# A change to a kernel

A Trainium2 kernel in raw Bass. Each change is traced through the code before it is run; then its result is given, and at the end why.

## The inputs

The reference program's inputs, by name, type and shape:

~~~text
L0_attn_x: float32 [16, 512, 256]
L0_attn_Wq: float32 [256, 256]
L0_attn_Wkv_short: float32 [256, 512]
L0_attn_Wkv_long: float32 [256, 512]
L0_attn_Wo: float32 [256, 256]
L0_attn_mix_weight: float32 []
L0_attn_decay_factor: float32 []
L0_ffn_wf: float32 [256, 256]
L0_ffn_uf: float32 [256, 256]
L0_ffn_bf: float32 [256]
L0_ffn_wi: float32 [256, 256]
L0_ffn_ui: float32 [256, 256]
L0_ffn_bi: float32 [256]
L0_ffn_wc: float32 [256, 256]
L0_ffn_uc: float32 [256, 256]
L0_ffn_bc: float32 [256]
L0_ffn_wo: float32 [256, 256]
L0_ffn_uo: float32 [256, 256]
L0_ffn_bo: float32 [256]
L0_ffn_in_c: float32 [256]
~~~

## The kernel

This version passes the check below. Parts that the changes do not touch are left out, as marked.

~~~python
import concourse.bass as bass
from concourse import mybir
from concourse.alu_op_type import AluOpType as ALU
from contextlib import ExitStack
F32 = mybir.dt.float32
F32R = mybir.dt.float32r
BF16 = mybir.dt.bfloat16
ACT = mybir.ActivationFunctionType
B, L, H = 16, 512, 256
P = 128
NH = 16
HD = H // NH
TC = L // P
KC = H // P
GH = 4
GATES = 3
UNITS = 2 * NH // GH
SLOTS = UNITS * TC
RING = 4
AHEAD = 8
SCALE = 0.25
LEAD = 3
BACK = 4
EPS = 1e-5
BIAS_ROW = 3 * HD
NB = 2 * (TC - 1) + 1
MAX_ROW = BIAS_ROW + NB
ROWS = MAX_ROW + 2
HALF = P // 2
TINY = 2.0 ** -20
VW = HD + 1
VHALF = 8 * VW + HD - 1
TASKS = {0: ("v", 2, 0), 3: ("v", 3, 0), 4: ("ot", 0, -1), 7: ("ot", 1, -1), 8: ("xt", 0, 1), 11: ("xt", 1, 1),
         12: ("kq", 0, 1), 15: ("kq", 1, 1), 16: ("kq", 2, 1), 19: ("wo", 0, -1), 20: ("wo", 1, -1),
         23: ("v", 0, 1), 24: ("v", 1, 1), 27: ("kq", 3, 1), 28: ("kq", 4, 1), 31: ("kq", 5, 1),
         2: ("pvt", UNITS - 1, -1)}
TASKS |= {4 * u + 6: ("pvt", u, 0) for u in range(UNITS - 1)}
TASKS |= {4 * u - 3: ("shift", u, 0) for u in range(1, UNITS)} | {SLOTS - 3: ("shift", 0, 1)}
NORM_SLOT = 25
COUNT = {"v": 4, "ot": 2, "wo": 2, "xt": 2, "kq": 6, "pvt": UNITS, "shift": UNITS}
def exists(b):
    return not isinstance(b, int) or 0 <= b < B
def wait(eng, sem, b, per, k):
    value = b * per + k
    if isinstance(value, int) and value <= 0:
        return
    eng.wait_ge(sem, value)
def bodies(body):
    for b in range(-1, B + 1):
        body(b)
def unit_of(b, u):
    return (b, u) if u < UNITS else (b + 1, u - UNITS)
def attention_phase(nc, shared, x, x1, Wq, Wks, Wkl, Wo, mix, decay, wx, uc, gate_bias, wo, uo, bo, in_c, ident, tri, eye, qrows, krows, kab):
    ctx = ExitStack()
    with ctx:
        sb = lambda n, s, d=F32: ctx.enter_context(nc.sbuf_tensor(n, s, d))
        pb = lambda n, s: ctx.enter_context(nc.psum_tensor(n, s, F32))
        sem = lambda n: ctx.enter_context(nc.semaphore(n))
        w_hi, w_lo = sb("w_hi", [P, 4, KC, H], F32R), sb("w_lo", [P, 4, KC, H], F32R)
        wv_hi, wv_lo = sb("wv_hi", [P, KC, 2, 2, P], F32R), sb("wv_lo", [P, KC, 2, 2, P], F32R)
        x_in, probs, id_sb, x1_stored = shared.x_step, shared.probs, shared.ident, shared.x1_stored
        x_res = sb("x_res", [P, TC, H])
        xt_h, xt_l = sb("xt_h", [P, KC, L], F32R), sb("xt_l", [P, KC, L], F32R)
        kq_h, kq_l = sb("kq_h", [P, 3, 2, L], F32R), sb("kq_l", [P, 3, 2, L], F32R)
        k_op = [sb(f"k_op{i}", [P, GH // 2, L], F32R) for i in range(RING)]
        q_op = [sb(f"q_op{i}", [P, GH // 2, L], F32R) for i in range(RING)]
        vals = sb("vals", [P, TC, 2, 2, VHALF])
        maxes = sb("maxes", [P, 2, 2, GH // 2, TC])
        shift_rows = sb("shift_rows", [GH * TC, 2, P], F32R)
        pv_sb = sb("pv_sb", [P, 2, L])
        rden = sb("rden", [P, 2, TC, GH])
        o_att = [sb(f"o_att{a}", [P, TC, NH, HD]) for a in range(2)]
        o_sum = sb("o_sum", [P, TC, H])
        ot_h, ot_l = sb("ot_h", [P, KC, L], F32R), sb("ot_l", [P, KC, L], F32R)
        res = sb("res", [P, TC, H])
        stats, mv = sb("stats", [P, TC, 6]), sb("mv", [P, TC, 2])
        veps, rstd, nmr = (sb(n, [P, TC]) for n in ("veps", "rstd", "nmr"))
        consts = sb("consts", [P, 3, TC])
        tri_sb, tri_b = sb("tri_sb", [P, 2, 2, P]), sb("tri_b", [P, 2, 2, P], BF16)
        eye_sb, eye_b = sb("eye_sb", [P, HALF]), sb("eye_b", [P, HALF], BF16)
        small = sb("small", [P, 16])
        MIX, DECAY, EXPM, DENOM, LONG, SHORT, C, ABS, FAR, NEAR, LAM, INV, SIGN, R = (small[:, i:i + 1] for i in range(14))
        TMP = small[:, 14:15]
        kab_sb = sb("kab_sb", [ROWS - BIAS_ROW, 4])
        NR = ROWS - BIAS_ROW
        stage = probs[:, :, :, :].rearrange("p a h n -> p (a h n)")
        st_q = stage[:, 0:512].rearrange("p (k n) -> p k n", k=KC)
        st_kv = [stage[:, 512 + 1024 * a:1536 + 1024 * a].rearrange("p (k n) -> p k n", k=KC) for a in range(2)]
        st_o = stage[:, 2560:3072].rearrange("p (k n) -> p k n", k=KC)
        rows_in = o_sum[:, :, :].rearrange("p t n -> p (t n)")
        rows_tmp = res[:, :, :].rearrange("p t n -> p (t n)")
        rows_out = ot_h[:, :, :].rearrange("p k n -> p (k n)")
        rows_h = ot_l[:, :, :].rearrange("p k n -> p (k n)")
        b_ps = [pb(f"b_ps{i}", [P, 2, L]) for i in range(2)]
        a_ps = [pb(f"a_ps{i}", [P, L]) for i in range(2)]
        pv_ps = pb("pv_ps", [P, L])
        work = pb("work", [P, L])
        const_in, rows_set, setup, ones_set, exp_mix = map(sem, ("const_in", "rows_set", "setup", "ones_set", "exp_mix"))
        x_loaded, res_loaded = map(sem, ("x_loaded", "res_loaded"))
        k_loaded = [sem(f"k_loaded{i}") for i in range(RING)]
        q_loaded = [sem(f"q_loaded{i}") for i in range(RING)]
        shift_loaded = [sem(f"shift_loaded{i}") for i in range(2)]
        full = {n: sem(f"{n}_full") for n in COUNT}
        b_full, a_full, pv_full = map(sem, ("b_full", "a_full", "pv_full"))
        a_reduced, exp_done, pv_copied = map(sem, ("a_reduced", "exp_done", "pv_copied"))
        xt_hi, kq_hi, ot_hi = map(sem, ("xt_hi", "kq_hi", "ot_hi"))
        rden_done, osum_done, bn_done, mv_done = map(sem, ("rden_done", "osum_done", "bn_done", "mv_done"))
        ln_step, normed = map(sem, ("ln_step", "normed"))
        done = {n: sem(f"{n}_done") for n in COUNT}
        w_hi_done, w_lo_done, rows_made, scales = map(sem, ("w_hi_done", "w_lo_done", "rows_made", "scales"))
        N_ROWS, N_SCALES, N_SETUP = 4, 13, 2
        weights = [(w_hi[:, 0, :, :], w_lo[:, 0, :, :], st_q, 1.0),
                   (w_hi[:, 1, :, :], w_lo[:, 1, :, :], st_kv[0][:, :, 0:H], 1.0),
                   (w_hi[:, 2, :, :], w_lo[:, 2, :, :], st_kv[1][:, :, 0:H], INV)]
        weights += [(wv_hi[:, k, :, a, :], wv_lo[:, k, :, a, :], st_kv[a][:, k, H:2 * H].rearrange("p (f n) -> p f n", f=2),
# ... lines 116 to 119 left out
        def _(sp):
# ... lines 121 to 128 left out
            for i in range(RING):
                for at in (0, HALF):
                    copy_words(q_op[i][at + BIAS_ROW:at + MAX_ROW, :, :],
                               rows_h[0:NB, 0:L].unsqueeze(1).to_broadcast([NB, GH // 2, L])).then_inc(rows_set, 16)
                    copy_words(k_op[i][at + BIAS_ROW:at + ROWS, :, :],
                               rows_out[0:NR, i % 2 * L:(i % 2 + 1) * L].unsqueeze(1).to_broadcast([NR, GH // 2, L])).then_inc(rows_set, 16)
            def load_rows(dst, h, part, half, pos, order, s):
                at = pos + HD * h
                for r, src in enumerate(order):
                    to = HALF * (h % 2) + HD * r
                    copy_words(dst[to:to + HD, h // 2, :], src[at:at + HD, part, half, :]).then_inc(s, 16)
            def projected(b, n):
                if isinstance(b, int):
                    wait(sp, done["kq"], b, 6, n)
            def load_k(b, u, h):
                if exists(b):
                    g, att = u // 2, u % 2
                    if h == 0:
                        projected(b, 3 * (g // 2) + 2 * att + 1)
                        wait(sp, b_full, b, 2 * SLOTS, 8 * (u - RING + 1))
                    load_rows(k_op[u % RING], h, 2 * att, g // 2, 64 * (g % 2), (kq_h, kq_l, kq_h), k_loaded[u % RING])
            def load_q(b, g, h):
                if exists(b):
                    if h == 0:
                        projected(b, 3 * (g // 2) + 2)
                        wait(sp, b_full, b, 2 * SLOTS, 2 * (8 * g - 14))
                    load_rows(q_op[g], h, 1, g // 2, 64 * (g % 2), (kq_h, kq_h, kq_l), q_loaded[g])
            def body(b):
                for s in range(SLOTS):
                    first = isinstance(b, int) and b == -1
                    if s % 4 == 0 and not (first and s == 20) or first and s == 18:
                        for h in range(GH):
                            load_k(*unit_of(b, (s + 3) // 4 + 3), h)
                    if s % 8 == 2:
                        bb, u = unit_of(b, (s + 14) // 4)
                        for h in range(GH):
                            load_q(bb, u // 2, h)
                    if s in TASKS and TASKS[s][0] == "shift":
                        _, u, off = TASKS[s]
                        bb = b + off
                        if exists(bb):
                            wait(sp, done["shift"], bb, UNITS, u + 1)
                            row = MAX_ROW + u % 2
                            copy_words(q_op[u // 2][row:row + HALF + 1:HALF, :, :].rearrange("r h (t n) -> r (h t) n", n=P),
                                       shift_rows[:, u % 2, :]).then_inc(shift_loaded[u % 2], 16)
            bodies(body)
            sp.wait_ge(full["xt"], 2 * B)
            sp.wait_ge(x1_stored, 16 + 16 * (B - 1))
            sp.dma_start(x_in[:, :, :], x1[0].rearrange("(c p) n -> p c n", p=P)).then_inc(shared.x_in, 16)
            sp.wait_ge(pv_full, B * SLOTS)
            for g, w in enumerate((wo, uo)):
                sp.dma_start(shared.stage_o[:, g, :, :], w.rearrange("(k p) n -> p k n", p=P)).then_inc(shared.output_in, 16)
# ... lines 181 to 188 left out
        def _(pool):
# ... lines 190 to 193 left out
            def body(b):
                bb = b - 1
                if exists(bb):
                    wait(pool, done["pvt"], bb, UNITS, UNITS)
                    pool.tensor_tensor(o_sum[:, :, :], o_att[0][:, :, :, :].rearrange("p t h d -> p t (h d)"),
                                       o_att[1][:, :, :, :].rearrange("p t h d -> p t (h d)"), ALU.add).then_inc(osum_done, 1)
                    wait(pool, mv_done, bb, TC, TC)
                    pool.tensor_tensor(veps[:, :], mv[:, :, 1], consts[:, 0, :], ALU.add).then_inc(ln_step, 1)
                    wait(pool, ln_step, bb, 4, 3 + 1)
                    pool.tensor_tensor(rstd[:, :], veps[:, :], consts[:, 1, :], ALU.pow).then_inc(ln_step, 1)
                    pool.tensor_tensor(nmr[:, :], mv[:, :, 0], consts[:, 2, :], ALU.mult).then_inc(ln_step, 1)
                    wait(pool, ln_step, bb, 4, 3 + 3)
                    pool.tensor_tensor(nmr[:, :], nmr[:, :], rstd[:, :], ALU.mult).then_inc(ln_step, 1)
            bodies(body)
        @block.scalar
        def _(act):
            act.dma_start(x_in[:, :, :], x[0].rearrange("(t p) n -> p t n", p=P)).then_inc(x_loaded, 16)
            act.wait_ge(const_in, 12 * 16)
            act.activation(EXPM, MIX, ACT.Exp, scale=-1.0).then_inc(exp_mix, 1)
            act.wait_ge(scales, N_SCALES)
            for hi, _, value, factor in weights:
                act.activation(hi, value, ACT.Copy, scale=factor).then_inc(w_hi_done, 1)
            def exp_pair(b, s, hp):
                wait(act, b_full, b, 2 * SLOTS, 2 * s + hp + 1)
                wait(act, pv_full, b, SLOTS, s - 1)
                act.activation(probs[:, s % 2, 2 * hp:2 * hp + 2, :], b_ps[hp][:, :, :], ACT.Exp,
                               scale=LAM if s // 4 % 2 else 1.0).then_inc(exp_done, 1)
            def part_or_values(b, s):
                if s not in TASKS or not exists(b + TASKS[s][2]):
                    return
                kind, n, off = TASKS[s]
                bb = b + off
                if kind in ("xt", "kq", "ot"):
                    dst, ready, scale = {"xt": (xt_h[:, n % 2, :], xt_hi, 1.0), "ot": (ot_h[:, n % 2, :], ot_hi, 1.0),
                                         "kq": (kq_h[:, n % 3, n // 3, :], kq_hi, SCALE if n % 3 == 1 else 1.0)}[kind]
                    wait(act, full[kind], bb, COUNT[kind], n + 1)
                    act.activation(dst, work[:, :], ACT.Copy, scale=scale).then_inc(ready, 1)
                if kind == "v":
                    wait(act, full["v"], bb, 4, n + 1)
                    if n == 2:
                        wait(act, pv_full, bb, SLOTS, 0)
                    for j in range(2):
                        src = work[:, 256 * j:256 * j + 256].rearrange("p (a h d) -> p a h d", a=2, d=HD)
                        dst = vals[:, 2 * (n % 2) + j, n // 2, :, 0:8 * VW].rearrange("p a (h e) -> p a h e", e=VW)[:, :, :, 0:HD]
                        act.activation(dst, src, ACT.Copy).then_inc(done["v"], 1)
            def body(b):
                for s in range(SLOTS):
                    if s == 1 and exists(b) and exists(b + 1):
                        act.dma_start(x_in[:, :, :], x[b + 1].rearrange("(t p) n -> p t n", p=P)).then_inc(x_loaded, 16)
                    if s == 21 and exists(b):
                        wait(act, done["wo"], b, 2, 0)
                        act.dma_start(x_res[:, :, :], x[b].rearrange("(t p) n -> p t n", p=P)).then_inc(res_loaded, 16)
                    if exists(b):
                        exp_pair(b, s, 0)
                    part_or_values(b, s)
                    if exists(b):
                        exp_pair(b, s, 1)
                    if 0 <= s - NORM_SLOT < TC and exists(b - 1):
                        t = s - NORM_SLOT
                        wait(act, ln_step, b - 1, 4, 3 + 4)
                        act.activation(res[:, t, :], res[:, t, :], ACT.Identity, bias=nmr[:, t:t + 1],
                                       scale=rstd[:, t:t + 1]).then_inc(normed, 1)
                        if t == TC - 1:
                            wait(act, normed, b - 1, TC, TC)
                            act.dma_start(x1[b - 1].rearrange("(t p) n -> p t n", p=P), res[:, :, :]).then_inc(x1_stored, 16)
                    if s % 4 == 0:
                        bb, u = (b, s // 4 - 1) if s else (b - 1, UNITS - 1)
                        if exists(bb):
                            wait(act, pv_full, bb, SLOTS, 4 * u + 4)
                            act.activation(pv_sb[:, u % 2, :], pv_ps[:, :], ACT.Copy).then_inc(pv_copied, 1)
            bodies(body)
        @block.vector
        def _(dve):
            made = {rows_made: 0, scales: 0}
            def step(count, *instructions):
                for i in instructions:
                    i.then_inc(count, 1)
                made[count] += len(instructions)
                dve.wait_ge(count, made[count])
# ... lines 273 to 287 left out
            def rows_of_bias():
                step(rows_made, dve.tensor_scalar(rows_out[0:NR, L:2 * L], rows_in[0:NR, L:2 * L], kab_sb[:, 2:3], None, ALU.mult),
                     dve.tensor_copy(rows_out[0:NR, 0:L], rows_in[0:NR, 0:L]),
                     dve.tensor_copy(rows_h[0:NB, 0:L], rows_tmp[0:NB, 0:L]),
                     dve.memset(TMP, 0.0))
                assert made[rows_made] == N_ROWS
# ... lines 294 to 297 left out
            def weights_rest(pieces):
                for n in pieces:
                    hi, lo, value, factor = weights[n]
                    dve.wait_ge(w_hi_done, n + 1)
                    dve.scalar_tensor_tensor(lo, value, factor, hi.bitcast(F32), ALU.mult, ALU.subtract).then_inc(w_lo_done, 1)
            weights_rest(range(3))
            def rest(dst, hi, sem_hi, kind, bb, n, scale):
                wait(dve, sem_hi, bb, COUNT[kind], n + 1)
                dve.scalar_tensor_tensor(dst, work[:, :], scale, hi.bitcast(F32), ALU.mult, ALU.subtract).then_inc(done[kind], 1)
            def body(b):
                for s in range(SLOTS):
                    if isinstance(b, int) and b == -1 and s == 12:
                        rows_of_bias()
                    if isinstance(b, int) and b == -1 and s == 13:
                        weights_rest(range(3, len(weights)))
                        dve.tensor_scalar(tri_b[:, :, :, :], tri_sb[:, :, :, :], R, None, ALU.mult).then_inc(setup, 1)
                        dve.tensor_copy(eye_b[:, :], eye_sb[:, :]).then_inc(setup, 1)
                    if s == 22 and exists(b - 1):
                        wait(dve, bn_done, b - 1, TC, TC)
                    bb, u = unit_of(b, (s + AHEAD) // 4)
                    def reduce(h, bb=bb, u=u, s=s):
                        if exists(bb):
                            wait(dve, a_full, bb, 16 * UNITS, 16 * u + 4 * (s % 4) + h + 1)
                            dve.reduce_max(maxes[:, u % 2, h % 2, h // 2, s % 4:s % 4 + 1], a_ps[h % 2][:, :],
                                           mybir.AxisListType.X).then_inc(a_reduced, 1)
                    before = 2 if s in TASKS and TASKS[s][0] == "pvt" else 3
                    for h in range(before):
                        reduce(h)
                    if s in TASKS and exists(b + TASKS[s][2]):
                        kind, n, off = TASKS[s]
                        bb = b + off
                        if kind == "xt":
                            rest(xt_l[:, n, :], xt_h[:, n, :], xt_hi, kind, bb, n, 1.0)
                        if kind == "kq":
                            rest(kq_l[:, n % 3, n // 3, :], kq_h[:, n % 3, n // 3, :], kq_hi, kind, bb, n, SCALE if n % 3 == 1 else 1.0)
                        if kind == "ot":
                            rest(ot_l[:, n, :], ot_h[:, n, :], ot_hi, kind, bb, n, 1.0)
                        if kind == "shift":
                            wait(dve, full["shift"], bb, UNITS, n + 1)
                            wait(dve, shift_loaded[n % 2], bb, 16 * UNITS // 2, 16 * (n // 2))
                            dve.tensor_scalar(shift_rows[:, n % 2, :], work[0:GH * TC, 0:P], -1.0, None, ALU.mult).then_inc(done["shift"], 1)
                        if kind == "pvt":
                            g, att = n // 2, n % 2
                            o = work[:, :].rearrange("p (t h e) -> p t h e", t=TC, h=GH)
                            wait(dve, full["pvt"], bb, UNITS, n + 1)
                            dve.reciprocal(rden[:, att, :, :], o[:, :, :, HD]).then_inc(rden_done, 1)
                            wait(dve, rden_done, bb, UNITS, n + 1)
                            if n < 2:
                                wait(dve, osum_done, bb, 1, 0)
                            dve.tensor_tensor(o_att[att][:, :, GH * g:GH * g + GH, :], o[:, :, :, 0:HD],
                                              rden[:, att, :, :].unsqueeze(3).to_broadcast([P, TC, GH, HD]),
                                              ALU.mult).then_inc(done["pvt"], 1)
                        if kind == "wo":
                            wait(dve, full["wo"], bb, 2, n + 1)
                            wait(dve, res_loaded, bb, 16, 16)
                            wait(dve, x1_stored, bb, 16, 16)
                            r = res[:, 2 * n:2 * n + 2, :]
                            dve.tensor_tensor(r, work[:, :].rearrange("p (t n) -> p t n", t=2), x_res[:, 2 * n:2 * n + 2, :],
                                              ALU.add).then_inc(done["wo"], 1)
                            wait(dve, done["wo"], bb, 2, n + 1)
                            for j in range(2):
                                dve.bn_stats(stats[:, 2 * n + j, :], res[:, 2 * n + j, :]).then_inc(bn_done, 1)
                    for h in range(before, GH):
                        reduce(h)
                    if s == 22 and exists(b - 1):
                        for t in range(TC):
                            dve.bn_aggr(mv[:, t, :], stats[:, t, :]).then_inc(mv_done, 1)
            bodies(body)
        @block.tensor
        def _(pe):
            pe.wait_ge(const_in, 12 * 16)
            def three(out, lhs, rhs):
                last = None
                pairs = [(k, a, c) for k in range(KC) for a, c in ((0, 0), (1, 0), (0, 1))]
                for i, (k, a, c) in enumerate(pairs):
                    last = pe.matmul(out, lhs(a, k), rhs(c, k), start=(i == 0), stop=(i == len(pairs) - 1))
                return last
            def diagonal(bank, which, h, chunk, last):
                at = HALF * (h % 2)
                for half in range(2):
                    yield pe.matmul(bank[:, P * chunk + HALF * half:P * chunk + HALF * half + HALF], tri_b[at:at + HALF, which, half, :],
                                    eye_b[at:at + HALF, :], start=False, stop=last and half == 1)
            def score_pair(b, s, hp):
                u, c = s // 4, s % 4
                q, k = q_op[u // 2], k_op[u % RING]
                if c == 0 and hp == 0:
                    wait(pe, shift_loaded[u % 2], b, 16 * UNITS // 2, 16 * (u // 2 + 1))
                wait(pe, exp_done, b, 2 * SLOTS, 2 * s + hp - 1)
                rows = MAX_ROW + 1 + u % 2
                for j in range(2):
                    last = pe.matmul(b_ps[hp][:, j, :], k[HALF * j:HALF * j + rows, hp, P * c:P * c + P], q[HALF * j:HALF * j + rows, hp, :],
                                     start=True, stop=u % 2 == 0)
                if u % 2:
                    for pair in zip(*(diagonal(b_ps[hp][:, j, :], 1, j, c, True) for j in range(2))):
                        last = pair[1]
                last.then_inc(b_full, 1)
            def score_for_max(b, s, h):
                bb, u = unit_of(b, (s + AHEAD) // 4)
                c = s % 4
                if not exists(bb):
                    return
                q, k = q_op[u // 2], k_op[u % RING]
                if c == 0 and h == 0:
                    wait(pe, k_loaded[u % RING], bb, 384, 192 * (u // RING + 1))
                    wait(pe, q_loaded[u // 2], bb, 192, 192)
                    if isinstance(bb, int) and bb == 0 and u == 0:
                        pe.wait_ge(rows_set, 16 * 4 * RING)
                        pe.wait_ge(setup, N_SETUP)
                        pe.wait_ge(ones_set, 1)
                wait(pe, a_reduced, bb, 16 * UNITS, 16 * u + 4 * c + h - 1)
                at = HALF * (h % 2)
                last = pe.matmul(a_ps[h % 2][:, :], q[at:at + MAX_ROW, h // 2, P * c:P * c + P], k[at:at + MAX_ROW, h // 2, :],
                                 start=True, stop=u % 2 == 0)
                if u % 2:
                    for last in diagonal(a_ps[h % 2][:, :], 0, h, c, True):
                        pass
                last.then_inc(a_full, 1)
            def weigh(b, s):
                u, c = s // 4, s % 4
                g, att = u // 2, u % 2
                wait(pe, exp_done, b, 2 * SLOTS, 2 * s + 2)
                if c == 0:
                    wait(pe, pv_copied, b, UNITS, u)
                    if u in (0, UNITS // 2):
                        wait(pe, done["v"], b, 8, 4 if u == 0 else 8)
                for h in range(GH):
                    at = VW * (GH * (g % 2) + h)
                    last = pe.matmul(pv_ps[32 * h:32 * h + 32, :], vals[:, c, g // 2, att, at:at + 32], probs[:, s % 2, h, :],
                                     start=(c == 0), stop=(c == TC - 1))
                last.then_inc(pv_full, 1)
            def work_task(b, s):
                kind, n, off = TASKS[s]
                bb = b + off
                if not exists(bb):
                    return
                for back in range(1, SLOTS + 1):
                    at, ob = (s - back, b) if s >= back else (s - back + SLOTS, b - 1)
                    if isinstance(ob, int) and ob < -1:
                        break
                    if at in TASKS and exists(ob + TASKS[at][2]):
                        k0, n0, off0 = TASKS[at]
                        per, m = (8, 2 * n0 + 2) if k0 == "v" else (COUNT[k0], n0 + 1)
                        wait(pe, done[k0], ob + off0, per, m)
                        break
                if kind == "xt":
                    wait(pe, x_loaded, bb, 16, 16)
                    for t in range(TC):
                        last = pe.transpose(work[:, P * t:P * t + P], x_in[:, t, P * n:P * n + P], id_sb[:, :])
                if kind == "kq":
                    w, half = (1, 0, 2)[n % 3], n // 3
                    if isinstance(bb, int) and bb == 0 and n == 0:
                        pe.wait_ge(w_lo_done, 3)
                    wait(pe, done["xt"], bb, 2, 2)
                    last = three(work[:, :], lambda a, k: (w_hi, w_lo)[a][:, w, k, P * half:P * half + P],
                                 lambda a, k: (xt_h, xt_l)[a][:, k, :])
                if kind == "v":
                    wait(pe, done["xt"], bb, 2, 2)
                    if isinstance(bb, int) and bb == 0 and n == 0:
                        pe.wait_ge(w_lo_done, len(weights))
                    for j in range(2):
                        t = 2 * (n % 2) + j
                        last = three(work[:, 256 * j:256 * j + 256], lambda a, k: (xt_h, xt_l)[a][:, k, P * t:P * t + P],
                                     lambda a, k: (wv_hi, wv_lo)[a][:, k, n // 2, :, :])
                if kind == "ot":
                    wait(pe, osum_done, bb, 1, 1)
                    for t in range(TC):
                        last = pe.transpose(work[:, P * t:P * t + P], o_sum[:, t, P * n:P * n + P], id_sb[:, :])
                if kind == "wo":
                    wait(pe, done["ot"], bb, 2, 2)
                    for j in range(2):
                        t = 2 * n + j
                        last = three(work[:, 256 * j:256 * j + 256], lambda a, k: (ot_h, ot_l)[a][:, k, P * t:P * t + P],
                                     lambda a, k: (w_hi, w_lo)[a][:, 3, k, :])
                if kind == "pvt":
                    wait(pe, pv_copied, bb, UNITS, n + 1)
                    for t in range(TC):
                        last = pe.transpose(work[:, P * t:P * t + P], pv_sb[:, n % 2, P * t:P * t + P], id_sb[:, :])
                if kind == "shift":
                    wait(pe, a_reduced, bb, 16 * UNITS, 16 * n + 16)
                    last = pe.transpose(work[0:GH * TC, 0:P], maxes[:, n % 2, :, :, :].rearrange("p a h t -> p (a h t)"), id_sb[:, :])
                last.then_inc(full[kind], 1)
            def body(b):
                for s in range(SLOTS):
                    if exists(b):
                        score_pair(b, s, 0)
                    score_for_max(b, s, 0)
                    score_for_max(b, s, 1)
                    if s in TASKS:
                        work_task(b, s)
                    if exists(b):
                        score_pair(b, s, 1)
                    score_for_max(b, s, 2)
                    score_for_max(b, s, 3)
                    bb, ss = (b, s - 1) if s else (b - 1, SLOTS - 1)
                    if exists(bb):
                        weigh(bb, ss)
            bodies(body)
class Shared:
    def __init__(self, nc, ctx):
        sb = lambda n, s: ctx.enter_context(nc.sbuf_tensor(n, s, F32))
        sem = lambda n: ctx.enter_context(nc.semaphore(n))
        self.ident = sb("ident_sb", [P, P])
        self.x_step = sb("x_step", [P, TC, H])
        self.bias_in, self.c_in, self.bo_row = sb("bias_in", [P, GATES, KC]), sb("c_in", [P, KC]), sb("bo_row", [P, H])
        self.probs = sb("probs", [P, 2, GH, L])
        stage = self.probs[:, :, :, :].rearrange("p a h n -> p (a h n)")
        self.stage_w = stage[:, 0:1536].rearrange("p (g k n) -> p g k n", g=GATES, k=KC)
        self.stage_u = stage[:, 1536:3072].rearrange("p (g k n) -> p g k n", g=GATES, k=KC)
        self.stage_o = stage[:, 3072:4096].rearrange("p (g k n) -> p g k n", g=2, k=KC)
        self.x1_stored, self.x_in, self.output_in, self.wx_in, self.uc_in, self.params_in = map(
            sem, ("x1_stored", "x_step_in", "output_in", "wx_in", "uc_in", "params_in"))
def recurrence_phase(nc, shared, x1, out):
    T = B
    ctx = ExitStack()
    with ctx:
        sb = lambda n, s, d=F32: ctx.enter_context(nc.sbuf_tensor(n, s, d))
        pb = lambda n, s: ctx.enter_context(nc.psum_tensor(n, s, F32))
        sem = lambda n: ctx.enter_context(nc.semaphore(n))
# ... lines 516 to 528 left out
        consts, fence = sb("consts2", [P, 3, TC]), sb("fence", [P, 1])
        gate_ps = [pb(f"gate_ps{i}", [P, L]) for i in range(GATES * KC)]
        work = [pb(f"work2_{i}", [P, L]) for i in range(2)]
        w_hi, w_lo, biased, state_set, state_hi_set, xs_full, xs_hi, xs_lo = map(sem, (
            "w2_hi_done", "w2_lo_done", "biased", "state_set", "state_hi_set", "xs_full", "xs_hi", "xs_lo"))
# ... lines 534 to 545 left out
        def rounds(eng, round_of_steps):
            round_of_steps(0, True, False)
            with eng.Fori(1, T // BACK - 1) as r:
                round_of_steps(r, False, False)
            round_of_steps(T // BACK - 1, False, True)
        @block.sync
        def _(sp):
            sp.wait_ge(shared.x1_stored, 16 + 16 * B)
            for t in range(BACK):
                sp.dma_start(x_back[:, t, :, :], tokens(x1[t])).then_inc(in_back[t], 16)
            for t in range(T):
                if t + BACK < T:
                    sp.wait_ge(sum_done, t + 1)
                    sp.dma_start(x_back[:, t % BACK, :, :], tokens(x1[t + BACK])).then_inc(in_back[t % BACK], 16)
                sp.wait_ge(normed, TC * (t + 1))
                sp.dma_start(tokens(out[t]), summed[:, t % BACK, :, :]).then_inc(stored[t % BACK], 16)
            for i in range(BACK):
                sp.wait_ge(stored[i], 16 * T // BACK)
        @block.gpsimd
        def _(pool):
# ... lines 566 to 570 left out
            def add_state(t):
                pool.tensor_tensor(hpre[:, t, 1:TC, :], hpre[:, t, 1:TC, :], c_out[:, 1:TC, :], ALU.add).then_inc(pool_added, 1)
            def scales(r, i, first):
                t = r * BACK + i
                if not first:
                    pool.wait_ge(normed, t * TC - (BACK - 1) * TC)
                pool.wait_ge(mv_done, t * TC + TC)
                pool.tensor_tensor(veps[:, i, :], mv[:, i, :, 1], consts[:, 0, :], ALU.add).then_inc(ln_step, 1)
                pool.wait_ge(ln_step, t * 4 + 3 + 1)
                pool.tensor_tensor(rstd[:, i, :], veps[:, i, :], consts[:, 1, :], ALU.pow).then_inc(ln_step, 1)
                pool.tensor_tensor(nmr[:, i, :], mv[:, i, :, 0], consts[:, 2, :], ALU.mult).then_inc(ln_step, 1)
                pool.wait_ge(ln_step, t * 4 + 3 + 3)
                pool.tensor_tensor(nmr[:, i, :], nmr[:, i, :], rstd[:, i, :], ALU.mult).then_inc(ln_step, 1)
            def round_of_steps(r, first, last):
                for i in range(BACK):
                    if i + LEAD < BACK or not last:
                        add_state(r * BACK + i + LEAD)
                    scales(r, i, first)
# ... lines 589 to 592 left out
        def _(act):
            def weight_hi(n):
                loaded, loads, hi, _, value, factor = pieces[n]
                act.wait_ge(loaded, 16 * loads)
                act.activation(hi, value, ACT.Copy, scale=factor).then_inc(w_hi, 1)
            def gate(t, n):
                k, g = n // GATES, n % GATES
                act.wait_ge(gate_full, t * 6 + n + 1)
                act.activation(act_out[:, k, g, :], gate_ps[n][:, :], ACT.Tanh, bias=bias[:, g, k:k + 1],
                               scale=0.5 if g < 2 else 1.0).then_inc(gate_done, 1)
            def state_hi(t, k):
                act.wait_ge(s_done, t * 2 + k + 1)
                act.activation(s_h[:, k, :], state[:, k, :], ACT.Copy).then_inc(s_hi, 1)
            def step_hi(t, k):
                act.wait_ge(xs_full, t * 2 + k + 1)
                act.activation(xt_h[:, k, :], work[k][:, :], ACT.Copy).then_inc(xs_hi, 1)
            def keep_hpre(t):
                act.wait_ge(hp_full, t * 2 + 1)
                act.activation(hpre[:, t, 0:2, :], work[0][:, :].rearrange("p (c n) -> p c n", c=2), ACT.Copy).then_inc(hp_done, 1)
            def load_step(t):
                act.dma_start(x_step[:, :, :], tokens(x1[t])).then_inc(x_in, 16)
# ... lines 614 to 639 left out
            with act.Fori(0, T - 3) as t:
                step(t, True, True, True)
            step(T - 3, True, True, False)
            step(T - 2, True, False, False)
            step(T - 1, False, False, False)
            def tanh_out(t):
                act.wait_ge(pool_added, t + 1)
                act.wait_ge(dve_added, t + 1)
                act.activation(hpre[:, t, :, :], hpre[:, t, :, :], ACT.Tanh).then_inc(tanh_done, 1)
            def normalise(r, i):
                t = r * BACK + i
                act.wait_ge(ln_step, t * 4 + 3 + 4)
                for c in range(TC):
                    act.activation(summed[:, i, c, :], summed[:, i, c, :], ACT.Identity, bias=nmr[:, i, c:c + 1],
                                   scale=rstd[:, i, c:c + 1]).then_inc(normed, 1)
            def round_of_steps(r, first, last):
                for i in range(BACK):
                    if i + LEAD < BACK or not last:
                        tanh_out(r * BACK + i + LEAD)
                    normalise(r, i)
# ... lines 660 to 663 left out
        def _(dve):
            def weight_lo(n):
                _, _, hi, lo, value, factor = pieces[n]
                dve.wait_ge(w_hi, n + 1)
                dve.scalar_tensor_tensor(lo, value, factor, hi.bitcast(F32), ALU.mult, ALU.subtract).then_inc(w_lo, 1)
            def step_lo(t, k):
                dve.wait_ge(xs_hi, t * 2 + k + 1)
                dve.tensor_tensor(xt_l[:, k, :], work[k][:, :], xt_h[:, k, :].bitcast(F32), ALU.subtract).then_inc(xs_lo, 1)
            def keep_hpre(t):
                dve.wait_ge(hp_full, t * 2 + 2)
                dve.tensor_copy(hpre[:, t, 2:4, :], work[1][:, :].rearrange("p (c n) -> p c n", c=2)).then_inc(hp_done, 1)
            def keep_state(t, k):
                dve.wait_ge(gate_done, t * 6 + 3 * k + 1)
                dve.scalar_tensor_tensor(keep[:, k, :], act_out[:, k, 0, :], 1.0, state[:, k, :], ALU.add, ALU.mult).then_inc(kept, 1)
            def add_gain(t, k):
                dve.wait_ge(gate_done, t * 6 + 3 * k + 3)
                dve.scalar_tensor_tensor(gain[:, k, :], act_out[:, k, 1, :], 1.0, act_out[:, k, 2, :], ALU.add, ALU.mult).then_inc(gained, 1)
                dve.wait_ge(kept, t * 2 + k + 1)
                dve.wait_ge(gained, t * 2 + k + 1)
                dve.scalar_tensor_tensor(state[:, k, :], keep[:, k, :], 0.5, gain[:, k, :], ALU.mult, ALU.add).then_inc(s_done, 1)
            def state_lo(t, k):
                dve.wait_ge(s_hi, t * 2 + k + 1)
                dve.tensor_tensor(s_l[:, k, :], state[:, k, :], s_h[:, k, :].bitcast(F32), ALU.subtract).then_inc(s_lo, 1)
# ... lines 687 to 707 left out
            def step(t, more, further):
                keep_state(t, 0)
                add_gain(t, 0)
                keep_state(t, 1)
                state_lo(t, 0)
                add_gain(t, 1)
                state_lo(t, 1)
                if more:
                    keep_hpre(t + 1)
                if further:
                    step_lo(t + 2, 0)
                    step_lo(t + 2, 1)
            with dve.Fori(0, T - 2) as t:
                step(t, True, True)
            step(T - 2, True, False)
            step(T - 1, False, False)
            for i in range(2):
# ... lines 725 to 729 left out
            def add_state(t):
                dve.tensor_tensor(hpre[:, t, 0, :], hpre[:, t, 0, :], c_out[:, 0, :], ALU.add).then_inc(dve_added, 1)
            def add_x(r, i, first):
                t = r * BACK + i
                dve.wait_ge(tanh_done, t + 1)
                dve.wait_ge(in_back[i], r * 16 + 16)
                if not first:
                    dve.wait_ge(stored[i], r * 16)
                dve.tensor_tensor(summed[:, i, :, :], x_back[:, i, :, :], hpre[:, t, :, :], ALU.add).then_inc(sum_done, 1)
            def round_of_steps(r, first, last):
                for i in range(BACK):
# ... lines 741 to 744 left out
                    if i + 1 < BACK:
                        add_x(r, i + 1, first)
                    elif not last:
                        add_x(r + 1, 0, False)
                    if i + LEAD < BACK or not last:
                        add_state(t + LEAD)
                    if not first:
                        dve.wait_ge(ln_step, t * 4 - (BACK - 1) * 4 + 3)
                    dve.wait_ge(bn_done, t * TC + TC)
# ... lines 754 to 756 left out
            for t in range(LEAD):
                add_state(t)
            add_x(0, 0, True)
            rounds(dve, round_of_steps)
        @block.tensor
        def _(pe):
            parts = [(0, 0), (1, 0), (0, 1)]
            def transpose_step(t, first):
                pe.wait_ge(x_in, t * 16 + 16)
                for k in range(KC):
                    if not first:
                        pe.wait_ge(hp_done, t * 2)
                    for c in range(TC):
                        last = pe.transpose(work[k][:, P * c:P * c + P], x_step[:, c, P * k:P * k + P], id_sb[:, :])
                    last.then_inc(xs_full, 1)
            def tokens_by(i, lhs, w, done):
                for j in range(2):
                    c = 2 * i + j
                    terms = [(k, a, d) for k in range(KC) for a, d in parts]
                    for m, (k, a, d) in enumerate(terms):
                        last = pe.matmul(work[i][:, H * j:H * j + H], lhs[a][:, k, P * c:P * c + P], (wo_h, wo_l)[d][:, w, k, :],
                                         start=(m == 0), stop=(m == len(terms) - 1))
                last.then_inc(done, 1)
            def gates_of(n, k, lhs, rhs, start, stop):
                g, mc = n % GATES, n // GATES
                for m, (a, d) in enumerate(parts):
                    last = pe.matmul(gate_ps[n][:, :], lhs[a][:, g, k, P * mc:P * mc + P], rhs[d][:, k, :],
                                     start=start and m == 0, stop=stop and m == len(parts) - 1)
                return last
            def from_x(t, first):
                pe.wait_ge(xs_lo, t * 2 + 2)
# ... lines 788 to 793 left out
                for n in range(GATES * KC):
                    if not first:
                        pe.wait_ge(gate_done, t * 6 - 5 + n)
                    for k in range(KC):
                        gates_of(n, k, (wx_h, wx_l), (xt_h, xt_l), k == 0, False)
            def from_state(t):
                for k in range(KC):
                    pe.wait_ge(s_lo, t * 2 + k + 1)
                    for n in range(GATES * KC):
                        last = gates_of(n, k, (uc_h, uc_l), (s_h, s_l), False, k == KC - 1)
                        if k == KC - 1:
                            last.then_inc(gate_full, 1)
            transpose_step(0, True)
            from_x(0, True)
            transpose_step(1, False)
            pe.wait_ge(w_lo, 3)
# ... lines 810 to 821 left out
def build(nc, x, Wq, Wkv_short, Wkv_long, Wo, mix, decay, wx, uc, gate_bias, wo, uo, bo, in_c,
          ident, tri, eye, qrows, krows, kab, out):
    x1 = nc.dram_tensor("x1_dram", [B, L, H], F32, kind="Internal").ap()
    with ExitStack() as ctx:
        shared = Shared(nc, ctx)
        attention_phase(nc, shared, x, x1, Wq, Wkv_short, Wkv_long, Wo, mix, decay, wx, uc, gate_bias, wo, uo, bo, in_c,
                        ident, tri, eye, qrows, krows, kab)
        recurrence_phase(nc, shared, x1, out)
def constants():
    import numpy as np
    pos = np.arange(L, dtype=np.float32)
    chunk = np.arange(L) // P
    rows = ROWS - BIAS_ROW
    q = np.zeros((NB, L), np.float32)
    k = np.zeros((rows, 2, L), np.float32)
    for n in range(1, TC):
        before, own = (chunk < n).astype(np.float32), (chunk == n).astype(np.float32)
        q[2 * n - 2], q[2 * n - 1] = before, before * (pos - P * n)
        k[2 * n - 2, 1], k[2 * n - 1, 1] = -2 * own * (pos - P * n), 2 * own
    q[NB - 1], k[NB - 1, 1] = 1, pos - L // 2
    k[NB, 0], k[NB + 1, 1] = 1, 1
    kab = np.zeros((rows, 2), np.float32)
    kab[:NB, 0], kab[NB:, 1] = 1, 1
    later = -2 * np.maximum(np.arange(P)[None, :] - np.arange(P)[:, None], 0).astype(np.float32)
    both = np.stack([later.T, later]).reshape(2, 2, P // 2, P).transpose(2, 0, 1, 3)
    return {"ident": np.eye(P, dtype=np.float32), "tri": np.concatenate([both, both]),
            "eye": np.concatenate([np.eye(P // 2, dtype=np.float32)] * 2), "qrows": q, "krows": k.reshape(rows, 2 * L), "kab": kab}
def kernel(**inputs):
    import numpy as np
# ... lines 851 to 864 left out
    args = [nc.dram_tensor(k, v.shape, mybir.dt.from_np(v.dtype), kind="ExternalInput").ap() for k, v in arrays.items()]
    out = nc.dram_tensor("out", (B, L, H), F32, kind="ExternalOutput").ap()
    build(nc, *args, out)
    result = run_bass_kernel_spmd(nc, [arrays], core_ids=[0])
    return result.results[0]["out"]
~~~

## The check

Each version is built for the chip and then run in the instruction-level simulator with its race detector on. The run must end, and the outputs must be finite and agree with the reference within bounds. A version can fail by a data race, a semaphore race, a deadlock, NaN or inf, wrong values, a read of memory that it has not written, or a refusal by the build. The simulator fills memory that was never written with NaN and refuses most reads of bytes that still belong to an earlier tile. The race detector takes semaphore waits and drains, with what follows from them, as order. Queue order serves between TensorE's matmuls and transposes, except in the row-tile case below; on another engine it does not order a compute instruction's write after an earlier compute instruction's read, whatever the distance. It also counts as data races, when nothing orders them, two engines on one PSUM bank and 32-partition quadrant, reads included; two matmuls from different row tiles of one tiling mode into one bank and quadrant; and two Pool instructions in which different Q7 cores both read or both write the same 16 partitions, the cores being counted from each operand's start partition. A wait on an engine's compute instruction covers its earlier compute instructions. Most reads of SBUF or PSUM bytes last written under another tensor's name are refused, padding included.

## Change 1, to the kernel above

~~~diff
--- before.py
+++ after.py
@@ -19,6 +19,7 @@
 RING = 4
 AHEAD = 8
 SCALE = 0.25
+PAIRS = 3
 LEAD = 3
 BACK = 4
 EPS = 1e-5
@@ -48,6 +49,8 @@
 def bodies(body):
     for b in range(-1, B + 1):
         body(b)
+def pair_of(b, s, i):
+    return (4 * (b * SLOTS + s) + i) % PAIRS
 def unit_of(b, u):
     return (b, u) if u < UNITS else (b + 1, u - UNITS)
 def attention_phase(nc, shared, x, x1, Wq, Wks, Wkl, Wo, mix, decay, wx, uc, gate_bias, wo, uo, bo, in_c, ident, tri, eye, qrows, krows, kab):
@@ -91,8 +94,7 @@
         rows_tmp = res[:, :, :].rearrange("p t n -> p (t n)")
         rows_out = ot_h[:, :, :].rearrange("p k n -> p (k n)")
         rows_h = ot_l[:, :, :].rearrange("p k n -> p (k n)")
-        b_ps = [pb(f"b_ps{i}", [P, 2, L]) for i in range(2)]
-        a_ps = [pb(f"a_ps{i}", [P, L]) for i in range(2)]
+        pairs_ps = [pb(f"pair_ps{i}", [P, 2, L]) for i in range(PAIRS)]
         pv_ps = pb("pv_ps", [P, L])
         work = pb("work", [P, L])
         const_in, rows_set, setup, ones_set, exp_mix = map(sem, ("const_in", "rows_set", "setup", "ones_set", "exp_mix"))
@@ -216,7 +218,7 @@
             def exp_pair(b, s, hp):
                 wait(act, b_full, b, 2 * SLOTS, 2 * s + hp + 1)
                 wait(act, pv_full, b, SLOTS, s - 1)
-                act.activation(probs[:, s % 2, 2 * hp:2 * hp + 2, :], b_ps[hp][:, :, :], ACT.Exp,
+                act.activation(probs[:, s % 2, 2 * hp:2 * hp + 2, :], pairs_ps[pair_of(b, s, 2 * hp)][:, :, :], ACT.Exp,
                                scale=LAM if s // 4 % 2 else 1.0).then_inc(exp_done, 1)
             def part_or_values(b, s):
                 if s not in TASKS or not exists(b + TASKS[s][2]):
@@ -315,14 +317,12 @@
                     if s == 22 and exists(b - 1):
                         wait(dve, bn_done, b - 1, TC, TC)
                     bb, u = unit_of(b, (s + AHEAD) // 4)
-                    def reduce(h, bb=bb, u=u, s=s):
+                    def reduce(hp, bb=bb, u=u, s=s):
                         if exists(bb):
-                            wait(dve, a_full, bb, 16 * UNITS, 16 * u + 4 * (s % 4) + h + 1)
-                            dve.reduce_max(maxes[:, u % 2, h % 2, h // 2, s % 4:s % 4 + 1], a_ps[h % 2][:, :],
+                            wait(dve, a_full, bb, 8 * UNITS, 8 * u + 2 * (s % 4) + hp + 1)
+                            dve.reduce_max(maxes[:, u % 2, :, hp, s % 4], pairs_ps[pair_of(b, s, 2 * hp + 1)][:, :, :],
                                            mybir.AxisListType.X).then_inc(a_reduced, 1)
-                    before = 2 if s in TASKS and TASKS[s][0] == "pvt" else 3
-                    for h in range(before):
-                        reduce(h)
+                    reduce(0)
                     if s in TASKS and exists(b + TASKS[s][2]):
                         kind, n, off = TASKS[s]
                         bb = b + off
@@ -357,8 +357,7 @@
                             wait(dve, done["wo"], bb, 2, n + 1)
                             for j in range(2):
                                 dve.bn_stats(stats[:, 2 * n + j, :], res[:, 2 * n + j, :]).then_inc(bn_done, 1)
-                    for h in range(before, GH):
-                        reduce(h)
+                    reduce(1)
                     if s == 22 and exists(b - 1):
                         for t in range(TC):
                             dve.bn_aggr(mv[:, t, :], stats[:, t, :]).then_inc(mv_done, 1)
@@ -377,41 +376,62 @@
                 for half in range(2):
                     yield pe.matmul(bank[:, P * chunk + HALF * half:P * chunk + HALF * half + HALF], tri_b[at:at + HALF, which, half, :],
                                     eye_b[at:at + HALF, :], start=False, stop=last and half == 1)
-            def score_pair(b, s, hp):
+            def scores_of(b, s, hp):
                 u, c = s // 4, s % 4
                 q, k = q_op[u // 2], k_op[u % RING]
+                banks = pairs_ps[pair_of(b, s, 2 * hp)]
                 if c == 0 and hp == 0:
                     wait(pe, shift_loaded[u % 2], b, 16 * UNITS // 2, 16 * (u // 2 + 1))
-                wait(pe, exp_done, b, 2 * SLOTS, 2 * s + hp - 1)
+                if exists(unit_of(b, (s + AHEAD) // 4)[0]):
+                    wait(pe, a_reduced, b, 2 * SLOTS, 2 * (s + AHEAD - 1) + hp + 1)
+                else:
+                    wait(pe, a_reduced, B, 2 * SLOTS, 0)
+                    wait(pe, exp_done, b, 2 * SLOTS, 2 * s - 2 + hp)
                 rows = MAX_ROW + 1 + u % 2
                 for j in range(2):
-                    last = pe.matmul(b_ps[hp][:, j, :], k[HALF * j:HALF * j + rows, hp, P * c:P * c + P], q[HALF * j:HALF * j + rows, hp, :],
+                    last = pe.matmul(banks[:, j, :], k[HALF * j:HALF * j + rows, hp, P * c:P * c + P], q[HALF * j:HALF * j + rows, hp, :],
                                      start=True, stop=u % 2 == 0)
-                if u % 2:
-                    for pair in zip(*(diagonal(b_ps[hp][:, j, :], 1, j, c, True) for j in range(2))):
-                        last = pair[1]
-                last.then_inc(b_full, 1)
-            def score_for_max(b, s, h):
+                return last, banks
+            def scores_for_max(b, s, hp):
                 bb, u = unit_of(b, (s + AHEAD) // 4)
                 c = s % 4
-                if not exists(bb):
-                    return
                 q, k = q_op[u // 2], k_op[u % RING]
-                if c == 0 and h == 0:
+                banks = pairs_ps[pair_of(b, s, 2 * hp + 1)]
+                if c == 0 and hp == 0:
                     wait(pe, k_loaded[u % RING], bb, 384, 192 * (u // RING + 1))
                     wait(pe, q_loaded[u // 2], bb, 192, 192)
                     if isinstance(bb, int) and bb == 0 and u == 0:
                         pe.wait_ge(rows_set, 16 * 4 * RING)
                         pe.wait_ge(setup, N_SETUP)
                         pe.wait_ge(ones_set, 1)
-                wait(pe, a_reduced, bb, 16 * UNITS, 16 * u + 4 * c + h - 1)
-                at = HALF * (h % 2)
-                last = pe.matmul(a_ps[h % 2][:, :], q[at:at + MAX_ROW, h // 2, P * c:P * c + P], k[at:at + MAX_ROW, h // 2, :],
-                                 start=True, stop=u % 2 == 0)
-                if u % 2:
-                    for last in diagonal(a_ps[h % 2][:, :], 0, h, c, True):
-                        pass
-                last.then_inc(a_full, 1)
+                if exists(b):
+                    wait(pe, exp_done, b, 2 * SLOTS, 2 * s + hp)
+                else:
+                    wait(pe, a_reduced, b, 2 * SLOTS, 2 * (s + AHEAD) - 2 + hp)
+                for j in range(2):
+                    at = HALF * j
+                    last = pe.matmul(banks[:, j, :], q[at:at + MAX_ROW, hp, P * c:P * c + P], k[at:at + MAX_ROW, hp, :],
+                                     start=True, stop=u % 2 == 0)
+                return last, banks
+            def diagonals(banks, which, c):
+                for pair in zip(*(diagonal(banks[:, j, :], which, j, c, True) for j in range(2))):
+                    last = pair[1]
+                return last
+            def scores(b, s, hp):
+                c, short = s % 4, s // 4 % 2
+                here, later = exists(b), exists(unit_of(b, (s + AHEAD) // 4)[0])
+                if here:
+                    b_last, b_banks = scores_of(b, s, hp)
+                    if not short:
+                        b_last.then_inc(b_full, 1)
+                if later:
+                    a_last, a_banks = scores_for_max(b, s, hp)
+                    if not short:
+                        a_last.then_inc(a_full, 1)
+                if short and here:
+                    diagonals(b_banks, 1, c).then_inc(b_full, 1)
+                if short and later:
+                    diagonals(a_banks, 0, c).then_inc(a_full, 1)
             def weigh(b, s):
                 u, c = s // 4, s % 4
                 g, att = u // 2, u % 2
@@ -473,21 +493,15 @@
                     for t in range(TC):
                         last = pe.transpose(work[:, P * t:P * t + P], pv_sb[:, n % 2, P * t:P * t + P], id_sb[:, :])
                 if kind == "shift":
-                    wait(pe, a_reduced, bb, 16 * UNITS, 16 * n + 16)
+                    wait(pe, a_reduced, bb, 8 * UNITS, 8 * n + 8)
                     last = pe.transpose(work[0:GH * TC, 0:P], maxes[:, n % 2, :, :, :].rearrange("p a h t -> p (a h t)"), id_sb[:, :])
                 last.then_inc(full[kind], 1)
             def body(b):
                 for s in range(SLOTS):
-                    if exists(b):
-                        score_pair(b, s, 0)
-                    score_for_max(b, s, 0)
-                    score_for_max(b, s, 1)
+                    scores(b, s, 0)
                     if s in TASKS:
                         work_task(b, s)
-                    if exists(b):
-                        score_pair(b, s, 1)
-                    score_for_max(b, s, 2)
-                    score_for_max(b, s, 3)
+                    scores(b, s, 1)
                     bb, ss = (b, s - 1) if s else (b - 1, SLOTS - 1)
                     if exists(bb):
                         weigh(bb, ss)
~~~

### Trace

1. Hunks in order.
   - Adds `PAIRS = 3` and `pair_of`, which gives `(4*(b*SLOTS+s)+i) % 3`.
   - PSUM: `b_ps` (4 banks) and `a_ps` (2) become `pairs_ps`, three tiles of two banks.
   - ACT: `exp_pair` reads `pairs_ps[pair_of(b, s, 2*hp)]`.
   - DVE: `reduce` handles two heads at once from index 2hp+1; `a_full` and `a_reduced` go from 128 to 64 per batch; the `before` split goes.
   - PE: `score_pair` and `score_for_max` become `scores_of`, `scores_for_max`, `diagonals` and `scores`, with new waits.
   - PE: the shift task waits at `8*n+8`; `body` makes two `scores` calls around the task.

2. Space and constants. UNITS = 8 and SLOTS = 32, so 2·SLOTS = 64 = 8·UNITS. PSUM: 3·2 + 1 + 1 = 8 banks, exactly full. Each `[:, j, :]` is 512 fp32, one bank.

3. Do both sides pick the same pair and count? PE's max product at (b,s,hp) uses index 4(32b+s)+2hp+1, and DVE uses the same. `b` is body's argument; `bb`, `u`, `s` are frozen as defaults before `bb = b + off` rebinds. DVE's wait is 64·bb+8u+2(s%4)+hp+1. Folded through `unit_of`, this is 64b+2(s+8)+hp+1. At b=-1, s=24, hp=0 it is 1, the first increment. At b=0, s=5, hp=1 it is 28. At b=15, s=23, hp=1 it is 1024 = 64·16. PE increments `a_full` once per hp, so the counts agree.

4. Is a pair reused before its reader ends, in a middle slot? The previous user is three indices back.
   - i=0: index -3 is max (s-1,0), count 2(s+7)+1. The code waits `2 * (s + AHEAD - 1) + hp + 1`, equal.
   - i=2: index -1 is max (s-1,1), count 2(s+7)+2. Equal.
   - i=1: index -2 is exp (s-1,1), count 2s. The code waits `2 * s + hp`, equal.
   - i=3: index 0 is exp (s,0), count 2s+1. Equal.

   Each reader had waited for its matmuls, so write, read and rewrite are chained.

5. The start, b=-1. Only odd indices exist, from s=24: -31, -29, -27, -25 give pairs 2, 1, 0, 2. (25,1) reuses that of (24,0) and waits -64+2·33-2+1 = 1, its reduction. Earlier values are nonpositive and skipped on fresh pairs. At b=0, s=0: index 0 waits 15, the reduction of index -3. Index 1 computes an `exp_done` value of 0, so no wait. Does that leave pair 1 open? Index -2 does not exist, so its last user is index -5, reduction 14. The wait for 15 just before it on PE covers 14. Index 2 waits 16, the reduction of index -1; index 3 waits exp 1.

6. The end, b=15, s≥24. Only even indices remain. The code waits `a_reduced` for 1024 and `exp_done` for 960+2s-2+hp locally. Six back from (24,0) is (22,i=2), exp local count 46 = 2·24-2. Three back are the maxima of slot 23, covered by 1024. At b=16 neither branch of `scores` runs; `weigh` of slot 31 runs, waiting for exp_done 1024.

7. Accumulation and row tiles. In a short unit the order is b main, a main, b diagonal, a diagonal. Can the a main product's `start=True` clear b's bits? The Trainium skill (PSUM) says the clear covers the output's 2 KiB bank on the written quadrants. The two indices differ by 1, hence different pairs and banks, so b's partial survives. `s // 4 % 2` has the parity of (s+8)//4, so `short` is right for both. Main products start at partition 64j and write bank j; `diagonal` with h=j reads `tri_b[64j:...]` and writes bank j. No bank receives two row tiles. `pair[1]` is the last matmul issued, and a wait on it covers earlier ones.

8. The reduction operand. Input is [128, 2, 512] in PSUM, output `maxes[:, u % 2, :, hp, s % 4]`, [128, 2] in SBUF. X reduces the innermost axis and leaves j. Head 2hp+j belongs at [h%2, h//2] = [j, hp], as before, so the shift transpose keeps its order. One PSUM input on VectorE is legal, and the skill's advanced-details page says one instruction may read several banks. Slots of unit u write all 2·2·4 entries before the transpose.

9. `maxes` reuse. Shift u runs at slot 4u-3 and waits 8u+8, the reduction of slot 4u-5, hp=1. Unit u+2 overwrites that parity from slot 4u; DVE waited `full["shift"]` at 4u-3. For u=0, slot 29 follows slots 24..27 and precedes the next write at slot 0.

10. Can the new PE wait for exp (s,0) within slot s close a cycle? That exp needs `b_full` 2s+1, incremented in `scores(b, s, 0)`, after diagonals if short, and `pv_full` s-1, from `weigh` at the end of PE slot s-1. Both precede. The tight place is s=0: ACT's v task n=2 waits `pv_full` 32b, which PE issues at the end of slot 0. PE first needs only exp (0,0), which ACT issues before that v task; exp (0,1) is not needed. Similarly the `pv_sb` copy follows exp (s,1) on ACT and waits for `weigh(s-1)`. That `weigh` needs exp (s-1,1), and `scores(b, s, 1)` needs exp (s,0). No cycle.

11. DVE in the loop. PE at (s,0) needs reduction (s-1,0); at (s,1) it needs (s-1,1), which stands after DVE's task of slot s-1. That task waits for PE's work of slot s-1, already issued, and for ACT's high part, queued after exp (s-1,0), which is fed. Pool's normalisation starts after slot 22 and ACT needs it at slot 25. No cycle here.

12. Waits removed with the old blocks. Did anyone else lean on the old exp_done or a_reduced waits? `load_k` and `load_q` order on `b_full`, still after every read by that scores group. The max products at that time read other units, or units used earlier in PE order. `probs` reuse rests on `pv_full`; `kq_h` rewrites rest on `k_loaded` and `q_loaded` waits, still before `work_task` at c=0. For `rden` and `o_att`, the PE chain over `done[k0]` is untouched.

13. The phase change. `gate_ps` lands on these six banks. PE has waited `a_reduced` 1024 and, in its last `weigh`, `exp_done` 1024, so its rewriting follows every reader. The start of `from_x` is partly left out; nothing printed there depends on the pair names.

14. Forecast. No fault was found. The riskiest access is the unguarded max product at b=0, s=0, hp=0, whose exp wait is zero. It is closed by the preceding `wait(pe, a_reduced, b, 2 * SLOTS, 2 * (s + AHEAD - 1) + hp + 1)`, which gives 15. Residual doubt lies in the builder's view of the two-bank reduction's shape. The version should pass.

Verdict before the run: it passes the check (chance of passing: 90 in 100).

### Result

The version passed the check. It also gave the right result on a Trainium2 chip.

## Why change 1 passed

A near version failed with a data race:

~~~text
PsumBankConflict: PSUM bank conflict (core 0): DVE READ(pair_ps2) and the earlier PE WRITE(pair_ps2) both use PSUM bank 4, partitions 0-31, and nothing orders them: the earlier instruction is PE instruction #57 and engine DVE is only synchronized with PE instructions through #40.
Prior Instruction I-10978 :  PE Matmult out=[dt.float32@pair_ps2_set:[[1024, 128], [1, 512]]] in=[dt.float32r@k_op0_set+512:[[1024, 55], [1, 512]], dt.float32r@q_op0_set+640:[[1024, 55], [1, 128]]] start_tensor_calc=True stop_tensor_calc=True tile_size=(64, 128) tile_position=(0, 0) 
[cut]
~~~

From that version to this one:

~~~diff
--- before.py
+++ after.py
@@ -383,5 +383,9 @@
                 if c == 0 and hp == 0:
                     wait(pe, shift_loaded[u % 2], b, 16 * UNITS // 2, 16 * (u // 2 + 1))
-                wait(pe, a_reduced, b, 2 * SLOTS, 2 * (s + AHEAD - 1) + hp + 1)
+                if exists(unit_of(b, (s + AHEAD) // 4)[0]):
+                    wait(pe, a_reduced, b, 2 * SLOTS, 2 * (s + AHEAD - 1) + hp + 1)
+                else:
+                    wait(pe, a_reduced, B, 2 * SLOTS, 0)
+                    wait(pe, exp_done, b, 2 * SLOTS, 2 * s - 2 + hp)
                 rows = MAX_ROW + 1 + u % 2
                 for j in range(2):
@@ -401,5 +405,8 @@
                         pe.wait_ge(setup, N_SETUP)
                         pe.wait_ge(ones_set, 1)
-                wait(pe, exp_done, b, 2 * SLOTS, 2 * s + hp)
+                if exists(b):
+                    wait(pe, exp_done, b, 2 * SLOTS, 2 * s + hp)
+                else:
+                    wait(pe, a_reduced, b, 2 * SLOTS, 2 * (s + AHEAD) - 2 + hp)
                 for j in range(2):
                     at = HALF * j
~~~

The ring of three pairs is easiest to break in the opening batch `b = -1`, where only max products exist. `pairs_ps[2]` is used by index -31 (slot 24, `hp` 0) and next by index -25 (slot 25, `hp` 1). No exp stands between them, so the only guard is `wait(pe, a_reduced, b, 2 * SLOTS, 2 * (s + AHEAD) - 2 + hp)`, worth -64 + 66 - 2 + 1 = 1: the first reduction.

The near version had only `wait(pe, exp_done, b, 2 * SLOTS, 2 * s + hp)`. That gives -64 + 51 = -13, and `value <= 0` returns without a wait. Its message names `pair_ps2`, bank 4, `k_op0_set+512` and `q_op0_set+640`: `hp` 1, chunk 1, 55 rows, so index -25. The reader is likely the reduction of index -31: after PE #40 come 12 matmuls of the `v` task and two each for indices -29 and -27, which makes #57 the first matmul of -25.

The deciding rule comes from the message and the check, and the Trainium skill's PSUM page agrees: two engines on one bank and quadrant need an order. The older kernel waited on `a_reduced` before each reuse of an `a_ps` bank, in this batch too.

The trace in hindsight. The forecast was right. Step 5 decided it: it lists pairs 2, 1, 0, 2 for indices -31 to -25 and finds the wait value 1 for (25,1), the very reuse that raced in the near version. Its other values recount too: 15 before index 0, 14 for index -5, 16 before index 2. Step 13 leaned on `from_x`, which is partly left out. The pass settles the doubt left in step 14 about the two-bank reduction's shape; the right result on the chip covers that operand there as well.

To carry over. When two streams come to share a ring of PSUM banks, work out each reuse wait where only one stream runs, and check that its value is positive and names the reader of the previous tile in that slot.
